# A change to a kernel

A Trainium2 kernel in raw Bass. Each change is traced through the code before it is run; then its result is given, and at the end why.

## The inputs

The reference program's inputs, by name, type and shape:

~~~text
L0_attn_x: float32 [8, 1024, 256]
L0_attn_w_attn: float32 [256, 768]
L0_attn_w_proj: float32 [256, 256]
L0_ffn_router_weight: float32 [64, 256]
L0_ffn_expert_bias: float32 [64]
L0_ffn_w1: float32 [64, 256, 128]
L0_ffn_w2: float32 [64, 128, 256]
L0_ffn_sw1: float32 [512, 256]
L0_ffn_sw2: float32 [256, 512]
L1_attn_W_qkv: float32 [256, 768]
L1_attn_b_qkv: float32 [768]
L1_attn_W_out: float32 [256, 256]
L1_attn_b_out: float32 [256]
L1_ffn_router_w: float32 [256, 8]
L1_ffn_router_bias: float32 []
L1_ffn_gate_w: float32 [8, 256, 128]
L1_ffn_up_w: float32 [8, 256, 128]
L1_ffn_down_w: float32 [8, 128, 256]
L1_ffn_s_gate_w: float32 [256, 512]
L1_ffn_s_up_w: float32 [256, 512]
L1_ffn_s_down_w: float32 [512, 256]
~~~

## The kernel

This version passes the check below. Parts that the changes do not touch are left out, as marked.

~~~python
import concourse.bass as bass
from concourse import mybir
from contextlib import ExitStack
fp32 = mybir.dt.float32
f32r = mybir.dt.float32r
bf16 = mybir.dt.bfloat16
i32 = mybir.dt.int32
ALU = mybir.AluOpType
ACT = mybir.ActivationFunctionType
AX = mybir.AxisListType
B, T, C = 8, 1024, 256
N = B * T
NH, HD = 16, 16
P = 128
KC = C // P
BLK = 512
TPB = BLK // P
GH = 4
NG = NH // GH
VW = HD + 1
KB = T // P
E0, K0, F0, SF0 = 64, 6, 128, 512
CAP = 2 * ((512 * K0 + E0 - 1) // E0)
E1, K1, F1, SF1 = 8, 4, 128, 512
XW = C + E0
PACK = 4
WORD = 2 ** PACK
EPS = 1e-5
def take(eng, *pairs):
    for sem, n in pairs:
        eng.sem_inc(sem, -n)
# ... lines 32 to 34 left out
    def sb(self, name, shape, dt=fp32):
        return self.ctx.enter_context(self.nc.sbuf_tensor(f"{self.name}_{name}", shape, dt))
    def ps(self, name, shape, dt=fp32):
        return self.ctx.enter_context(self.nc.psum_tensor(f"{self.name}_{name}", shape, dt))
    def sem(self, name):
        self.sems.append(self.nc.alloc_semaphore(f"{self.name}_{name}"))
        return self.sems[-1]
# ... lines 42 to 47 left out
def pipeline(e, stages, depth, peeled=0):
    start, last = depth // 2, 2 * B - 1
# ... lines 50 to 60 left out
def phase_qkv(nc, x_d, w_d, qh_d, ql_d, kh_d, kl_d, v_d):
    with Phase(nc, "qkv") as ph:
        wf = ph.sb("wf", [P, KC, 3 * C])
        wh = ph.sb("wh", [P, KC, 3 * C], f32r)
        wl = ph.sb("wl", [P, KC, 3 * C], f32r)
        ident = ph.sb("ident", [P, P])
# ... lines 67 to 72 left out
        xn = ph.sb("xn", [P, TPB, C])
        xh = ph.sb("xh", [P, 2, KC, BLK], f32r)
        xl = ph.sb("xl", [P, 2, KC, BLK], f32r)
        oh = ph.sb("oh", [P, 2, 4, BLK], f32r)
        ol = ph.sb("ol", [P, 2, 4, BLK], f32r)
        vo = ph.sb("vo", [P, 2, NG, TPB, GH * VW])
        t_ps = ph.ps("t_ps", [P, KC, BLK])
        qk = ph.ps("qk", [P, 4, BLK])
        vp = ph.ps("vp", [P, TPB, C])
        w_loaded = ph.sem("w_loaded")
        pe_consts = ph.sem("pe_consts")
        ones_ready = ph.sem("ones_ready")
# ... lines 85 to 92 left out
        xh_ready = ph.sem("xh_ready")
        xl_ready = ph.sem("xl_ready")
        qk_ready = ph.sem("qk_ready")
        oh_ready = ph.sem("oh_ready")
        ol_ready = ph.sem("ol_ready")
        v_ready = ph.sem("v_ready")
        vo_ready = ph.sem("vo_ready")
        qk_read = ph.sem("qk_read")
        v_read = ph.sem("v_read")
# ... lines 102 to 107 left out
        def in_order(a):
            return a.rearrange("p (t q) -> p q t", t=TPB)
        with nc.Block() as block:
# ... lines 111 to 209 left out
            def _(e):
# ... lines 211 to 213 left out
                def stages(a, b):
                    if b is not None:
                        j = b[1]
                        e.wait_ge(xl_ready, 1)
                        for c in range(4):
                            e.wait_ge(qk_read, c + 1)
                            cols = slice(c * P, (c + 1) * P)
                            product(e, qk[:, c], (lambda k: wh[:, k, cols], lambda k: wl[:, k, cols]),
                                    (lambda k: xh[:, j, k], lambda k: xl[:, j, k]), KC).then_inc(qk_ready, 1)
# ... lines 223 to 230 left out
                    if b is not None:
                        e.wait_ge(v_read, 1)
                        for t in range(TPB):
                            cols = slice(t * P, (t + 1) * P)
                            i = product(e, vp[:, t], (lambda k: xh[:, j, k, cols], lambda k: xl[:, j, k, cols]),
                                        (lambda k: wh[:, k, 2 * C:3 * C], lambda k: wl[:, k, 2 * C:3 * C]), KC)
                        i.then_inc(v_ready, 1)
                        take(e, (v_read, 1))
                pipeline(e, stages, 2)
def phase_softmax_attention(nc, qh_d, ql_d, kh_d, kl_d, v_d, o_d, zeroed):
# ... lines 241 to 246 left out
    with Phase(nc, "att") as ph:
# ... lines 248 to 328 left out
        with nc.Block() as block:
            @block.sync
            def _(e):
                def load(g, j):
# ... lines 333 to 338 left out
                    e.dma_start(vs[:, j, :, 0:GH * VW], v_rows[g]).then_inc(stack_loaded[j], 16)
# ... lines 340 to 409 left out
            def _(e):
# ... lines 411 to 414 left out
                e.memset(vs[:, :, :, GH * VW:].rearrange("p j k c -> p (j k) c"), 0.0).then_inc(consts_pe, 1)
# ... lines 416 to 419 left out
                with e.Fori(0, G):
                    for n in range(NPC):
# ... lines 422 to 424 left out
                        if h == q // 4:
                            e.tensor_tensor_reduce(kept[:, n % MBUF, 0:w], m_ps[:, n % MBUF, 0:w], causal[:, BLK - w:], 1.0,
                                                   -3e38, ALU.add, ALU.max, mx[:, h, at, q:q + 1]).then_inc(m_free, 1)
# ... lines 428 to 436 left out
            def _(e):
                def maxima():
                    e.wait_ge(maxt_ready, 1)
                    e.activation(nmt[:], e_ps[0:32, 0, 1, BLK - P:BLK], ACT.Copy, scale=-1.0).then_inc(nmt_ready, 1)
                    take(e, (maxt_ready, 1))
                def outputs(h, products_done):
                    e.wait_ge(pv_done, products_done)
                    e.wait_ge(ot_stored[h], 16)
                    e.activation(ot[:, h], o_ps[:], ACT.Copy).then_inc(ot_ready, 1)
# ... lines 446 to 582 left out
        self.eng, self.sem, self.n = eng, sem, 0
# ... lines 584 to 601 left out
    step(e.affine_select(out=ident[:], in_=ident[:], compare_op=ALU.not_equal, fill=1.0, base=0,
                         pattern=[[-1, ident.shape[0]]], channel_multiplier=1))
def split_weights(e, step, wf, wh, wl):
    step(e.tensor_copy(wh[:], wf[:]))
    step(e.tensor_tensor(wl[:], wf[:], wh[:].bitcast(fp32), ALU.subtract))
def parts3(ah, al, bh, bl):
    return ((ah, bh), (ah, bl), (al, bh))
def product(e, out, lhs, rhs, n_k, first=True, last=True, **kw):
    terms = [(a(k), b(k)) for k in range(n_k) for a, b in parts3(lhs[0], lhs[1], rhs[0], rhs[1])]
    for n, (a, b) in enumerate(terms):
        i = e.matmul(out, a, b, start=first and n == 0, stop=last and n == len(terms) - 1, **kw)
    return i
def variance(e, step, src, st, mv, ve, var_ready):
# ... lines 615 to 620 left out
    e.tensor_scalar(ve[:], mv[:, :, 1], EPS, None, ALU.add).then_inc(var_ready, 1)
def scaling(e, mv, rs, nmr, rstd_ready, signal):
    e.wait_ge(rstd_ready, 1)
    e.scalar_tensor_tensor(nmr[:], mv[:, :, 0], -1.0, rs[:], ALU.mult, ALU.mult).then_inc(signal, 1)
    take(e, (rstd_ready, 1))
def phase_project_route(nc, layer, o_d, rden_d, x_d, wp_d, rw_d, rb_d, yb_d, xo_d, xh_d, xl_d, xg_d, rt_d):
    E, K, NB = (E0, K0, E0) if layer == 0 else (E1, K1, 1)
    with Phase(nc, f"prj{layer}") as ph:
        wf = ph.sb("wf", [P, KC, C + E])
        wh = ph.sb("wh", [P, KC, C + E], f32r)
        wl = ph.sb("wl", [P, KC, C + E], f32r)
        rbias = ph.sb("rbias", [P, NB])
        ident = ph.sb("ident", [P, P])
# ... lines 634 to 648 left out
        xn = ph.sb("xn", [P, 2, TPB, XW])
        xh = ph.sb("xh", [P, 2, KC, BLK], f32r)
        xl = ph.sb("xl", [P, 2, KC, BLK], f32r)
        sc = ph.sb("sc", [P, 2, TPB, E])
        sb = ph.sb("sb", [P, TPB, E + 8 - K])
# ... lines 654 to 660 left out
        t_ps = ph.ps("t_ps", [P, KC, BLK])
# ... lines 662 to 672 left out
        w_loaded = ph.sem("w_loaded")
        pe_consts = ph.sem("pe_consts")
# ... lines 675 to 697 left out
        xh_ready = ph.sem("xh_ready")
        xl_ready = ph.sem("xl_ready")
# ... lines 700 to 721 left out
        with nc.Block() as block:
            @block.sync
            def _(e):
                def load_o(b, j):
                    for k in range(KC):
                        heads = o_heads[b, j, k]
                        e.dma_start(o[:, j, k], heads[:, 0:HD]).then_inc(o_loaded[j], 16)
# ... lines 729 to 732 left out
                def stages(a, b, c, d):
# ... lines 734 to 740 left out
                    if d is not None:
                        j = d[1]
                        e.wait_ge(xhl_relayed, 1)
                        e.dma_start(turned(xh_d)[d[0], j], xh[:, j].bitcast(fp32)).then_inc(x_stored[j], 16)
                        e.dma_start(turned(xl_d)[d[0], j], xl[:, j].bitcast(fp32)).then_inc(x_stored[j], 16)
# ... lines 746 to 751 left out
                    if d is not None:
# ... lines 753 to 755 left out
                        if layer == 0:
                            e.wait_ge(weights_ready, 1)
                            e.dma_start(tiles(xg_d[0:N])[d[0], d[1]], xn[:, d[1]]).then_inc(r_stored[d[1]], 16)
                            take(e, (weights_ready, 1))
                for b in range(B):
                    e.dma_start(den[:, b], den_rows[b, HD]).then_inc(den_loaded[min(b, 1)], 16)
                e.dma_start(wf[:, :, 0:C], wp_d).then_inc(w_loaded, 16)
                e.dma_start(wf[:, :, C:C + E], rw_d).then_inc(w_loaded, 16)
                e.dma_start(rbias[:], rb_d.rearrange("(o n) -> o n", o=1).broadcast_to((P, NB))).then_inc(w_loaded, 16)
                if layer == 1:
                    e.dma_start(ybias[:], yb_d.rearrange("(o n) -> o n", o=1).broadcast_to((P, C))
                                ).then_inc(w_loaded, 16)
# ... lines 768 to 780 left out
            def _(e):
# ... lines 782 to 789 left out
                e.sem_inc(pe_consts, 1)
                step.close()
                def stages(a, b, c, d):
# ... lines 793 to 796 left out
                    if b is not None:
# ... lines 798 to 803 left out
                        e.tensor_tensor(xo[:, j], x[:, j], yn[:], ALU.add).then_inc(xo_ready, 1)
# ... lines 805 to 807 left out
            def _(e):
# ... lines 809 to 813 left out
                e.wait_ge(w_loaded, 48 if layer == 0 else 64)
# ... lines 815 to 817 left out
                e.sem_inc(pe_consts, 1)
# ... lines 819 to 830 left out
                def divide(j):
                    e.wait_ge(o_loaded[j], 4 * 16)
                    e.tensor_tensor(att[:], o[:, j], rden[:, j], ALU.mult).then_inc(att_ready, 1)
# ... lines 834 to 870 left out
                def stages(a, b, c, d):
# ... lines 872 to 885 left out
                    if a is not None:
                        e.wait_ge(ah_ready, 1)
                        e.tensor_tensor(al[:], att[:], ah[:].bitcast(fp32), ALU.subtract).then_inc(al_ready, 1)
                        take(e, (ah_ready, 1))
                    if c is not None:
                        e.wait_ge(xh_ready, 1)
                        e.tensor_tensor(xl[:, c[1]], t_ps[:], xh[:, c[1]].bitcast(fp32), ALU.subtract
                                        ).then_inc(xl_ready, 1)
# ... lines 894 to 899 left out
            def _(e):
# ... lines 901 to 904 left out
                def stages(a, b, c, d):
# ... lines 906 to 922 left out
                    if a is not None:
                        e.wait_ge(att_ready, 1)
                        e.sem_inc(o_free, 1)
                        e.activation(ah[:], att[:], ACT.Copy).then_inc(ah_ready, 1)
# ... lines 927 to 936 left out
                    if c is not None:
                        e.wait_ge(x_stored[c[1]], X_STORES)
                        e.wait_ge(xn_turned, 1)
                        e.activation(xh[:, c[1]], t_ps[:], ACT.Copy).then_inc(xh_ready, 1)
                        take(e, (x_stored[c[1]], X_STORES), (xn_turned, 1))
                    if d is not None:
                        e.wait_ge(choice_turned, 1)
                        e.activation(rt[:, d[1]], r_ps[:], ACT.Copy).then_inc(rt_ready, 1)
# ... lines 945 to 951 left out
            def _(e):
                e.wait_ge(pe_consts, 2)
# ... lines 954 to 960 left out
                def stages(a, b, c, d):
                    if b is not None:
                        e.wait_ge(al_ready, 1)
                        e.wait_ge(y_free, 1)
                        for t in range(TPB):
                            cols = slice(t * P, (t + 1) * P)
# ... lines 967 to 970 left out
                    if d is not None:
                        e.wait_ge(xl_ready, 1)
                        e.sem_inc(xhl_relayed, 1)
                        for t in range(TPB):
                            cols = slice(t * P, (t + 1) * P)
# ... lines 976 to 979 left out
                    if c is not None:
                        turn(xn[:, c[1]], xn_ready).then_inc(xn_turned, 1)
                        take(e, (xn_ready, TPB))
                    if d is not None:
                        e.wait_ge(choice_ready, 1)
                        for t in range(TPB):
                            cols = slice(t * (P // PACK), (t + 1) * (P // PACK))
# ... lines 987 to 991 left out
def phase_shared_and_experts(nc, xh_d, xl_d, s1_d, s2_d, mt_d, sh_d, acc0_d, acc1_d, xg_d, w1_d, w2_d):
# ... lines 993 to 1014 left out
    with Phase(nc, "moe") as ph:
# ... lines 1016 to 1021 left out
        xh = ph.sb("xh", [P, 2, KC, BLK], f32r)
        xl = ph.sb("xl", [P, 2, KC, BLK], f32r)
# ... lines 1024 to 1032 left out
        both = ph.sb("both", [E0, 2, CAP])
# ... lines 1034 to 1039 left out
        ident = ph.sb("ident", [P, P])
# ... lines 1041 to 1049 left out
        t_ps = ph.ps("t_ps", [P, 2, KC, CAP])
# ... lines 1051 to 1053 left out
        w_loaded = [ph.sem(f"w_loaded{n}") for n in range(2)]
# ... lines 1055 to 1089 left out
        with nc.Block() as block:
            @block.sync
            def _(e):
                def load(m):
                    b, j = m // 2, m % 2
                    e.dma_start(xh[:, j].bitcast(fp32), turned(xh_d)[b, j]).then_inc(loaded[j], 16)
                    e.dma_start(xl[:, j].bitcast(fp32), turned(xl_d)[b, j]).then_inc(loaded[j], 16)
# ... lines 1097 to 1109 left out
                e.dma_start(w1f[:], s1_d).then_inc(w_loaded[0], 16)
                load(0)
                e.wait_ge(choice_loaded, 32)
                e.wait_ge(w_loaded[0], 16)
                e.dma_start(w2f[:], s2_d).then_inc(w_loaded[1], 16)
# ... lines 1115 to 1133 left out
            def _(e):
# ... lines 1135 to 1160 left out
                for n in range(PAIRS):
                    if n + 2 < PAIRS:
                        gather(n + 2)
                    for j in range(2):
# ... lines 1165 to 1168 left out
                        e.indirect_dma_start(accs[j], bass.IndirectOffsetOnAxis(ap=slots[:, expert:expert + 1], axis=0),
                                             y[:, expert % NW], None, compute_op=ALU.add).then_inc(added[j], 16)
# ... lines 1171 to 1173 left out
            def _(e):
# ... lines 1175 to 1182 left out
                def unpack():
                    step(e.tensor_scalar(group[:], first[:], 1.0 / WORD, -(WORD - 1) / (2.0 * WORD), ALU.mult, ALU.add))
                    step(e.tensor_scalar(group[:], group[:], 2.0 ** 23, -2.0 ** 23, ALU.add, ALU.add))
                    step(e.scalar_tensor_tensor(left[:], group[:], -float(WORD), first[:], ALU.mult, ALU.add))
                    step(e.tensor_scalar(group[:], group[:], float(PACK), None, ALU.mult))
                    for i in range(PACK):
                        weight = float(2 ** (PACK - 1 - i))
                        step(e.tensor_scalar(bit[:], left[:], weight, None, ALU.is_ge))
                        step(e.scalar_tensor_tensor(token[:, :, i], group[:], -float(i), bit[:], ALU.add, ALU.mult))
                        step(e.scalar_tensor_tensor(left[:], bit[:], -weight, left[:], ALU.mult, ALU.add))
                def split(n, high, low, full):
                    e.wait_ge(w_high, n + 1)
                    step(e.tensor_tensor(low[:], full[:], high[:].bitcast(fp32), ALU.subtract))
# ... lines 1196 to 1204 left out
                step(e.tensor_scalar(first[:], val[0:E0], 0.0, float(WORD * GROUPS), ALU.is_gt, ALU.mult))
                step(e.tensor_tensor(both[:, 0], val[0:E0], first[:], ALU.add))
# ... lines 1207 to 1213 left out
                step(e.tensor_tensor(left[:], left[:], slot_no[:], ALU.mult))
                step(e.tensor_scalar(first[:], first[:], -1.0, float(N), ALU.mult, ALU.add))
                e.tensor_tensor(first[:], first[:], left[:], ALU.add).then_inc(list_ready, 1)
                e.wait_ge(list_turned, 1)
                e.tensor_copy(slots[:], i_ps).then_inc(slots_ready, 1)
                def low(k):
                    kind, m, f = piece(k)
                    if kind == "hidden" and m >= ON_POOL:
                        e.wait_ge(gelu_done, NF * m + f + 1)
                        e.tensor_tensor(hl[:, m % 2, f], hg[:, m % 2, f], hh[:, m % 2, f].bitcast(fp32), ALU.subtract
                                        ).then_inc(dve_low, 1)
                for n in range(PAIRS):
                    ks = pieces(n)
                    e.wait_ge(x_turned, n + 1)
                    e.tensor_copy(xt[:].rearrange("p j k c -> p (j k c)"), t_ps[:].rearrange("p j k c -> p (j k c)")
# ... lines 1229 to 1233 left out
                    for j in range(2):
                        e.wait_ge(ey_ready, n + 1)
                        expert = 2 * n + j
                        e.tensor_scalar(y[:, expert % NW], ey_ps[:, j], xs[:, expert % NW, C + expert:C + expert + 1],
                                        None, ALU.mult).then_inc(scaled, 1)
# ... lines 1239 to 1241 left out
            def _(e):
                for i in range(2):
                    e.dma_start(bits[i * E0:(i + 1) * E0], mt_d[:, i * GROUPS:(i + 1) * GROUPS]).then_inc(choice_loaded, 16)
                for n, (high, full) in enumerate(((w1h, w1f), (w2h, w2f))):
                    e.wait_ge(w_loaded[n], 16)
                    e.activation(high[:], full[:], ACT.Copy).then_inc(w_high, 1)
# ... lines 1248 to 1251 left out
                def follow(k):
# ... lines 1253 to 1258 left out
                    elif part % 2:
# ... lines 1260 to 1262 left out
                        e.activation(out[:, m % 2, part - 1:part + 1], y_ps[:, part - 1:part + 1], ACT.Copy
# ... lines 1264 to 1274 left out
            def _(e):
                def hidden(m, f):
# ... lines 1277 to 1281 left out
                    cols = slice(f * P, (f + 1) * P)
                    product(e, h_ps[:, n % HB], (lambda k: w1h[:, k, cols], lambda k: w1l[:, k, cols]),
                            (lambda k: xh[:, m % 2, k], lambda k: xl[:, m % 2, k]), KC).then_inc(h_ready, 1)
                def output(m, t):
# ... lines 1286 to 1292 left out
                    cols = slice(t * P, (t + 1) * P)
                    product(e, y_ps[:, t], (lambda k: hh[:, m % 2, k, cols], lambda k: hl[:, m % 2, k, cols]),
# ... lines 1295 to 1308 left out
                e.transpose(i_ps, first[:], ident[0:E0, 0:E0]).then_inc(list_turned, 1)
                e.wait_ge(slots_ready, 1)
                for n in range(PAIRS):
                    ks = pieces(n)
                    e.wait_ge(gathered[n % SETS], 32 * (n // SETS + 1))
                    for j in range(2):
                        for k in range(KC):
                            i = e.transpose(t_ps[:, j, k], xs[:, (2 * n + j) % NW, k * P:(k + 1) * P],
                                            ident[0:CAP, 0:CAP])
# ... lines 1318 to 1333 left out
                    for k in ks[2:]:
                        shared(k)
def phase_linear_qkv(nc, x1_d, sh_d, acc0_d, acc1_d, w_d, bqk_d, bv_d, x2_d, fq_d, fk_d, fkt_d, v_d):
    FE = 1e-4
    with Phase(nc, "lqk") as ph:
        wf = ph.sb("wf", [P, KC, 3 * C])
        wh = ph.sb("wh", [P, KC, 3 * C], f32r)
# ... lines 1341 to 1347 stand in the diff
        a0 = ph.sb("a0", [P, 2, TPB, C])
        a1 = ph.sb("a1", [P, 2, TPB, C])
        a2 = ph.sb("a2", [P, 2, TPB, C])
        x2 = ph.sb("x2", [P, 2, TPB, C])
        yn = ph.sb("yn", [P, TPB, C])
        st = ph.sb("st", [P, 2, TPB, 6])
        mv = ph.sb("mv", [P, 2, TPB, 2])
        ve = ph.sb("ve", [P, 2, TPB])
        rs = ph.sb("rs", [P, 2, TPB])
        nmr = ph.sb("nmr", [P, 2, TPB])
        xn = ph.sb("xn", [P, TPB, C])
        xh = ph.sb("xh", [P, 2, KC, BLK], f32r)
        xl = ph.sb("xl", [P, 2, KC, BLK], f32r)
        ex = ph.sb("ex", [P, 4, BLK])
        phi = ph.sb("phi", [P, 2, 4, BLK])
        kt = ph.sb("kt", [P, 2, 2, TPB, P])
        vo = ph.sb("vo", [P, 2, 2, TPB, NH // 2 * VW])
        t_ps = ph.ps("t_ps", [P, 2, BLK])
        qk = ph.ps("qk", [P, 4, BLK])
        vp = ph.ps("vp", [P, TPB, C])
        w_loaded = ph.sem("w_loaded")
        pe_consts = ph.sem("pe_consts")
        ones_ready = ph.sem("ones_ready")
# ... lines 1371 to 1377 left out
        yvar_ready = ph.sem("yvar_ready")
        yrstd_ready = ph.sem("yrstd_ready")
        y_scale = ph.sem("y_scale")
        yn_ready = ph.sem("yn_ready")
        xvar_ready = ph.sem("xvar_ready")
        xrstd_ready = ph.sem("xrstd_ready")
        x_scale = ph.sem("x_scale")
        xn_ready = ph.sem("xn_ready")
        xn_turned = ph.sem("xn_turned")
        xh_ready = ph.sem("xh_ready")
        xl_ready = ph.sem("xl_ready")
        qk_ready = ph.sem("qk_ready")
        exp_ready = ph.sem("exp_ready")
        phi_done = ph.sem("phi_done")
        k_turned = ph.sem("k_turned")
        kt_ready = ph.sem("kt_ready")
        v_ready = ph.sem("v_ready")
        vo_ready = ph.sem("vo_ready")
        x2_stored = [ph.sem(f"x2_stored{j}") for j in range(2)]
        stored = [ph.sem(f"stored{j}") for j in range(2)]
        STORES = 16 * (1 + 2 + 1)
        def tiles(d):
            return d.rearrange("(b j p t) c -> b j p (t c)", j=2, t=TPB, p=P)
        def turned(d):
            return d.rearrange("(b c p) (j t) -> b j p c t", b=B, p=P, j=2)
        kt_v = fkt_d.rearrange("(b f j p t) c -> b j p f (t c)", b=B, f=2, j=2, t=TPB)
        v_v = v_d.rearrange("(b f j p t) c -> b j p f (t c)", b=B, f=2, j=2, t=TPB)
        def in_order(a):
            return a.rearrange("p (t q) -> p q t", t=TPB)
        def flat(a):
            return a.rearrange("p t c -> p (t c)")
        with nc.Block() as block:
            @block.sync
            def _(e):
# ... lines 1412 to 1416 left out
                def stages(a, b, c):
                    if b is not None:
                        j = b[1]
                        e.wait_ge(inputs_used, 1)
                        e.dma_start(tiles(x2_d)[b[0], j], flat(x2[:, j])).then_inc(x2_stored[j], 16)
                        if not final(b):
                            load(b[0] + 1, j)
                        take(e, (inputs_used, 1))
                    if c is not None:
                        j = c[1]
                        e.wait_ge(vo_ready, 1)
                        e.dma_start(v_v[c[0], j], vo[:, j].rearrange("p f t c -> p f (t c)")).then_inc(stored[j], 16)
                        e.wait_ge(kt_ready, 1)
                        for d, k in ((fq_d, 0), (fk_d, 2)):
                            e.dma_start(turned(d)[c[0], j], phi[:, j, k:k + 2]).then_inc(stored[j], 16)
                        e.dma_start(kt_v[c[0], j], kt[:, j].rearrange("p f t c -> p f (t c)")).then_inc(stored[j], 16)
# ... lines 1433 to 1439 stand in the diff
            @block.gpsimd
            def _(e):
                step = Chain(e, pool_chain)
                identity(e, step, ident)
                step(e.memset(mhalf[:], -0.5))
                e.sem_inc(pe_consts, 1)
                step(e.memset(vo[:].rearrange("p j f t (h d) -> p (j f t h) d", d=VW)[:, :, HD:VW], 1.0))
                e.sem_inc(ones_ready, 1)
                step.close()
                def stages(a, b, c):
                    if a is not None:
                        j = a[1]
                        e.wait_ge(a_loaded[j], 48)
                        step(e.tensor_tensor(a0[:, j], a0[:, j], a1[:, j], ALU.add))
                        e.tensor_tensor(a0[:, j], a0[:, j], a2[:, j], ALU.add).then_inc(sum_ready, 1)
# ... lines 1455 to 1464 left out
                pipeline(e, stages, 3)
            @block.vector
            def _(e):
                step = Chain(e, dve_chain)
                e.wait_ge(w_loaded, 48)
                step(e.tensor_scalar(wf[:, :, 0:C], wf[:, :, 0:C], HD ** -0.5, None, ALU.mult))
                step(e.tensor_scalar(bqk[:, 0:2], bqk[:, 0:2], HD ** -0.5, None, ALU.mult))
# ... lines 1472 to 1479 stand in the diff
                        j = b[1]
                        e.wait_ge(x_loaded[j], 16)
                        e.wait_ge(yn_ready, 1)
                        step(e.tensor_tensor(x2[:, j], x1[:, j], yn[:], ALU.add))
                        e.sem_inc(inputs_used, 1)
                        variance(e, step, x2[:, j], st[:, 1], mv[:, 1], ve[:, 1], xvar_ready)
# ... lines 1486 to 1491 left out
                        scaling(e, mv[:, 1], rs[:, 1], nmr[:, 1], xrstd_ready, x_scale)
                    if a is not None:
                        scaling(e, mv[:, 0], rs[:, 0], nmr[:, 0], yrstd_ready, y_scale)
                    if c is not None:
                        j = c[1]
                        for half in (slice(0, 2), slice(2, 4)):
# ... lines 1498 to 1515 stand in the diff
                                        ).then_inc(xl_ready, 1)
                        take(e, (xh_ready, 1))
                    step.close()
                pipeline(e, stages, 3)
# ... lines 1520 to 1525 stand in the diff
                def exponential(k):
                    e.wait_ge(qk_ready, k + 1)
                    e.activation(ex[:, k], qk[:, k], ACT.Exp, bias=bqk[:, k:k + 1]).then_inc(exp_ready, 1)
                def stages(a, b, c):
                    if c is not None:
                        e.wait_ge(stored[c[1]], STORES)
# ... lines 1532 to 1534 left out
                    if b is not None:
                        e.wait_ge(x_scale, 1)
                        for t in range(TPB):
                            e.activation(xn[:, t], x2[:, b[1], t], ACT.Identity, bias=nmr[:, 1, t:t + 1],
# ... lines 1539 to 1547 left out
                        for t in range(TPB):
                            i = e.activation(yn[:, t], a0[:, j, t], ACT.Identity, bias=nmr[:, 0, t:t + 1],
                                             scale=rs[:, 0, t:t + 1])
                        i.then_inc(yn_ready, 1)
                        take(e, (x2_stored[j], 16), (y_scale, 1))
                    if b is not None:
                        e.wait_ge(xn_turned, 1)
# ... lines 1555 to 1564 stand in the diff
                    e.wait_ge(stored[j], STORES)
            @block.tensor
            def _(e):
                e.wait_ge(pe_consts, 2)
                def stages(a, b, c):
                    if c is not None:
                        j = c[1]
                        e.wait_ge(xl_ready, 1)
# ... lines 1573 to 1579 stand in the diff
                            e.wait_ge(xn_ready, t + 1)
                            for k in range(KC):
                                i = e.transpose(t_ps[:, k, t * P:(t + 1) * P], xn[:, t, k * P:(k + 1) * P], ident[:])
                        i.then_inc(xn_turned, 1)
                        take(e, (xn_ready, TPB))
# ... lines 1585 to 1592 stand in the diff
                            e.wait_ge(xl_ready, 1)
                        e.wait_ge(phi_done, 4)
                        for f in range(2):
                            for t in range(TPB):
                                i = e.transpose(t_ps[:, f, t * P:(t + 1) * P],
                                                phi[:, c[1], 2 + f].rearrange("p (q t) -> p t q", t=TPB)[:, t], ident[:])
                        i.then_inc(k_turned, 1)
                        take(e, (phi_done, 4))
                pipeline(e, stages, 3)
def phase_linear_attention(nc, fq_d, fk_d, fkt_d, v_d, o_d):
    G, F, R, S = 2 * B, 8, 4, 2
    NBUF = 4
    RT, ST = P // R, P // S
    with Phase(nc, "lin") as ph:
# ... lines 1607 to 1610 left out
        vs = ph.sb("vs", [P, NBUF, KB, F * VW])
# ... lines 1612 to 1619 left out
        s_ps = ph.ps("s_ps", [P, F, VW])
# ... lines 1621 to 1642 left out
        with nc.Block() as block:
# ... lines 1644 to 1666 left out
            def _(e):
                step = Chain(e, pool_chain)
                step(e.memset(own[:], 1.0))
                step(e.affine_select(out=own[:], in_=own[:], compare_op=ALU.is_ge, fill=0.0, base=0,
                                     pattern=[[-HD, F]], channel_multiplier=1))
                step(e.affine_select(out=own[:], in_=own[:], compare_op=ALU.is_ge, fill=0.0, base=HD - 1,
                                     pattern=[[HD, F]], channel_multiplier=-1))
# ... lines 1674 to 1688 left out
            def _(e):
# ... lines 1690 to 1693 left out
                def low_masks(n):
                    e.wait_ge(a_low, n + 1)
                    e.tensor_tensor(am[:, n % 2, 0:F // 2].rearrange("p (r h) q -> p r h q", h=2),
                                    a_ps[:, 0:2, 0:2 * P].rearrange("p r (h q) -> p r h q", h=2),
                                    tri[:].unsqueeze(1).unsqueeze(1).broadcast_to((P, 2, 2, P)), ALU.mult
                                    ).then_inc(low_masked, 1)
                def group(par, more):
                    for c in range(KB):
                        if c + 1 < KB or more:
                            low_masks(c + 1)
                        if c < KB - 1:
                            e.wait_ge(s_ready, c + 1)
                            e.tensor_tensor(state[:, par, :, 0:VW], s_ps[:], own[:].unsqueeze(2)
                                            .broadcast_to((P, F, VW)), ALU.mult).then_inc(state_ready, 1)
# ... lines 1708 to 1717 left out
            def _(e):
                def expand(j, n, half):
                    cols = slice(half * BLK, (half + 1) * BLK)
                    i = e.activation(qx[:, j, n, cols], fq[:, j, cols], ACT.Copy, scale=side[:, n:n + 1])
                    if (n, half) == (1, 1):
                        i.then_inc(qx_ready, 1)
                def outputs(h):
                    e.wait_ge(ot_stored[h], 16)
                    take(e, (ot_stored[h], 16))
                    for s in range(S):
                        e.wait_ge(o_ready, s + 1)
                        e.activation(ot[:, h, s], o_ps[:, s], ACT.Copy).then_inc(ot_ready, 1)
                    take(e, (o_ready, S))
                def group(j, first, more):
                    for c in range(KB):
                        e.wait_ge(a_high, c + 1)
                        e.activation(am[:, c % 2, F // 2:].rearrange("p (r h) q -> p r h q", h=2),
                                     a_ps[:, 2:4, 0:2 * P].rearrange("p r (h q) -> p r h q", h=2), ACT.Copy
# ... lines 1736 to 1764 left out
            def _(e):
                def chunk_scores(j, c, seen):
                    cols = slice(c * P, (c + 1) * P)
# ... lines 1768 to 1774 left out
                def chunk_outputs(j, c):
                    par = j % 2
                    cols = slice(c * P, (c + 1) * P)
# ... lines 1778 to 1787 left out
                    if c < KB - 1:
                        e.matmul(s_ps[:].rearrange("p h d -> p (h d)"), kt[:, j, c], vs[:, j, c], start=c == 0,
                                 stop=True, skip_group_check=True).then_inc(s_ready, 1)
# ... lines 1791 to 1823 left out
def phase_project_ffn(nc, o_d, rden_d, x_d, wp_d, rw_d, rb_d, yb_d, x3_d, wt_d, weights, out_d):
    E, K = E1, K1
# ... lines 1826 to 1828 left out
    with Phase(nc, "fin") as ph:
# ... lines 1830 to 1836 left out
        wh = ph.sb("wh", [P, KC, C + E], f32r)
        wl = ph.sb("wl", [P, KC, C + E], f32r)
# ... lines 1839 to 1841 left out
        ident = ph.sb("ident", [P, P])
# ... lines 1843 to 1852 left out
        xh = ph.sb("xh", [P, 2, KC, BLK], f32r)
        xl = ph.sb("xl", [P, 2, KC, BLK], f32r)
# ... lines 1855 to 1867 left out
        sb = ph.sb("sb", [P, TPB, E + 8 - K])
# ... lines 1869 to 1885 left out
        w_loaded = ph.sem("w_loaded")
        pe_consts = ph.sem("pe_consts")
# ... lines 1888 to 1911 left out
        xh_ready = ph.sem("xh_ready")
        xl_ready = ph.sem("xl_ready")
# ... lines 1914 to 1956 left out
        with nc.Block() as block:
            @block.sync
            def _(e):
                def load_o(b, j):
                    for k in range(KC):
                        heads = o_heads[b, j, k]
                        e.dma_start(o[:, k], heads[:, 0:HD]).then_inc(o_loaded, 16)
# ... lines 1964 to 2008 left out
                e.dma_start(den[:, 0], den_rows[0, HD]).then_inc(den_loaded[0], 16)
                e.dma_start(wf[:, :, 0:C], wp_d).then_inc(w_loaded, 16)
                e.dma_start(wf[:, :, C:C + E], rw_d).then_inc(w_loaded, 16)
                e.dma_start(rbias[:], rb_d.rearrange("(o n) -> o n", o=1).broadcast_to((P, 1))).then_inc(w_loaded, 16)
                e.dma_start(ybias[:], yb_d.rearrange("(o n) -> o n", o=1).broadcast_to((P, C))).then_inc(w_loaded, 16)
# ... lines 2014 to 2018 left out
                for b in range(1, B):
                    e.dma_start(den[:, b], den_rows[b, HD]).then_inc(den_loaded[1], 16)
# ... lines 2021 to 2040 left out
            def _(e):
# ... lines 2042 to 2044 left out
                e.sem_inc(pe_consts, 1)
# ... lines 2046 to 2066 left out
            def _(e):
# ... lines 2068 to 2072 left out
                def divide():
                    e.wait_ge(o_loaded, 4 * 16)
                    e.tensor_tensor(att, o[:], rden[:], ALU.mult).then_inc(att_ready, 1)
                    take(e, (o_loaded, 4 * 16))
                def attended_low():
                    e.wait_ge(ah_ready, 1)
                    e.tensor_tensor(al[:], att, ah[:].bitcast(fp32), ALU.subtract).then_inc(al_ready, 1)
# ... lines 2080 to 2093 left out
                def normal_low(j):
                    e.wait_ge(xh_ready, 1)
                    e.tensor_tensor(xl[:, j], w_ps[:], xh[:, j].bitcast(fp32), ALU.subtract).then_inc(xl_ready, 1)
# ... lines 2097 to 2127 left out
                def split(n):
                    e.wait_ge(high_ready, n + 1)
                    e.tensor_tensor(fl[n][:], raw[:, n], fh[n][:].bitcast(fp32), ALU.subtract).then_inc(low_ready, 1)
# ... lines 2131 to 2162 left out
                def result():
                    e.wait_ge(x3_loaded, 16)
                    e.wait_ge(fn_ready, 1)
                    e.tensor_tensor(yf, yf, x3[:], ALU.add).then_inc(out_ready, 1)
# ... lines 2167 to 2189 left out
                e.wait_ge(w_loaded, 64)
# ... lines 2191 to 2195 left out
                e.sem_inc(pe_consts, 1)
# ... lines 2197 to 2225 left out
            def _(e):
                def attended_high():
                    e.wait_ge(att_ready, 1)
                    e.sem_inc(o_free, 1)
                    e.activation(ah[:], att, ACT.Copy).then_inc(ah_ready, 1)
# ... lines 2231 to 2244 left out
                def normal_high(j):
                    e.wait_ge(xn_turned, 1)
                    e.activation(xh[:, j], w_ps[:], ACT.Copy).then_inc(xh_ready, 1)
# ... lines 2248 to 2252 left out
                def routed():
                    e.wait_ge(choice_turned, 1)
                    e.activation(rt[:], r_ps, ACT.Copy).then_inc(rt_ready, 1)
                    take(e, (choice_turned, 1))
                def split(n):
                    e.wait_ge(raw_loaded[n], 32)
                    e.activation(fh[n][:], raw[:, n], ACT.Copy).then_inc(high_ready, 1)
                def copy_result():
                    e.wait_ge(out_stored, 16)
                    e.wait_ge(f_ready, 1)
                    e.activation(yf, f_ps[:], ACT.Copy).then_inc(f_copied, 1)
# ... lines 2264 to 2272 left out
                def body(b, j, prev, back, front):
                    for c in range(NCH):
# ... lines 2275 to 2281 left out
                        e.activation(hh[:, c % 3], hid[:, c % 2], ACT.Copy).then_inc(hh_ready, 1)
# ... lines 2283 to 2315 left out
            def _(e):
                def project():
# ... lines 2318 to 2320 left out
                    for t in range(TPB):
                        cols = slice(t * P, (t + 1) * P)
# ... lines 2323 to 2333 left out
                def logit_product(j):
                    e.wait_ge(xl_ready, 1)
                    for t in range(TPB):
                        cols = slice(t * P, (t + 1) * P)
                        for k in range(KC):
                            e.matmul(l_ps[:, t], xh[:, j, k, cols], wr[:, k], start=k == 0, stop=False,
                                     skip_group_check=True)
# ... lines 2341 to 2350 left out
                def gate_up(j, c):
                    e.wait_ge(gu_free, c + 1)
                    cols = slice(block_of(c) * P, (block_of(c) + 1) * P)
                    for ps, n, ready in ((g_ps, 0, g_ready), (u_ps, 1, u_ready)):
                        product(e, ps[:, c % 2], (lambda k: fh[n][:, k, cols], lambda k: fl[n][:, k, cols]),
                                (lambda k: xh[:, j, k], lambda k: xl[:, j, k]), KC).then_inc(ready, 1)
                def down_product(c, wait):
# ... lines 2358 to 2361 left out
                    for t in range(TPB):
                        cols = slice(t * P, (t + 1) * P)
# ... lines 2364 to 2387 left out
                e.wait_ge(pe_consts, 2)
# ... lines 2389 to 2474 left out
~~~

## The check

Each version is built for the chip and then run in the instruction-level simulator with its race detector on. The run must end, and the outputs must be finite and agree with the reference within bounds. A version can fail by a data race, a semaphore race, a deadlock, NaN or inf, wrong values, a read of memory that it has not written, or a refusal by the build. The simulator fills memory that was never written with NaN and refuses most reads of bytes that still belong to an earlier tile. The race detector takes semaphore waits and drains, with what follows from them, as order. Queue order serves between TensorE's matmuls and transposes, except in the row-tile case below; on another engine it does not order a compute instruction's write after an earlier compute instruction's read, whatever the distance. It also counts as data races, when nothing orders them, two engines on one PSUM bank and 32-partition quadrant, reads included; two matmuls from different row tiles of one tiling mode into one bank and quadrant; and two Pool instructions in which different Q7 cores both read or both write the same 16 partitions, the cores being counted from each operand's start partition. A wait on an engine's compute instruction covers its earlier compute instructions. Most reads of SBUF or PSUM bytes last written under another tensor's name are refused, padding included.

## Change 1, to the kernel above

~~~diff
--- before.py
+++ after.py
@@ -1341,7 +1341,11 @@
         wl = ph.sb("wl", [P, KC, 3 * C], f32r)
         bqk = ph.sb("bqk", [P, 4])
         bqk1 = ph.sb("bqk1", [P, 4])
-        bv = ph.sb("bv", [P, C])
+        bv = ph.sb("bv", [1, C])
+        bvh = ph.sb("bvh", [1, C], f32r)
+        bvl = ph.sb("bvl", [1, C], f32r)
+        onef = ph.sb("onef", [1, P])
+        one = ph.sb("one", [1, P], f32r)
         ident = ph.sb("ident", [P, P])
         mhalf = ph.sb("mhalf", [P, TPB])
         x1 = ph.sb("x1", [P, 2, TPB, C])
@@ -1433,7 +1437,7 @@
                         take(e, (vo_ready, 1), (kt_ready, 1))
                 e.dma_start(wf[:], w_d).then_inc(w_loaded, 16)
                 e.dma_start(bqk[:], bqk_d).then_inc(w_loaded, 16)
-                e.dma_start(bv[:], bv_d.rearrange("(o n) -> o n", o=1).broadcast_to((P, C))).then_inc(w_loaded, 16)
+                e.dma_start(bv[:], bv_d.rearrange("(o n) -> o n", o=1)).then_inc(w_loaded, 16)
                 for j in range(2):
                     load(0, j)
                 pipeline(e, stages, 3, peeled=1)
@@ -1472,8 +1476,10 @@
                 step(e.tensor_scalar(bqk1[:], bqk[:], 1.0 + FE, None, ALU.add))
                 e.sem_inc(bias_ready, 1)
                 split_weights(e, step, wf, wh, wl)
+                split_weights(e, step, bv, bvh, bvl)
+                step(e.memset(onef[:], 1.0))
+                step(e.tensor_copy(one[:], onef[:]))
                 e.sem_inc(pe_consts, 1)
-                e.wait_ge(ones_ready, 1)
                 step.close()
                 def stages(a, b, c):
                     if b is not None:
@@ -1498,18 +1504,9 @@
                             e.wait_ge(exp_ready, half.stop)
                             step(e.tensor_scalar(ex[:, half], ex[:, half], 1.0, FE, ALU.min, ALU.add))
                             for k in range(half.start, half.stop):
-                                e.scalar_tensor_tensor(phi[:, j, k].rearrange("p (q t) -> p q t", t=TPB),
-                                                       in_order(qk[:, k]), bqk1[:, k:k + 1], in_order(ex[:, k]),
-                                                       ALU.add, ALU.max).then_inc(phi_done, 1)
-                        e.wait_ge(v_ready, 1)
-                        for f in range(2):
-                            cols = slice(f * P, (f + 1) * P)
-                            i = e.tensor_tensor(vo[:, j, f].rearrange("p t (h d) -> p t h d", d=VW)[:, :, :, 0:HD],
-                                                vp[:, :, cols].rearrange("p t (h d) -> p t h d", d=HD),
-                                                bv[:, cols].rearrange("p (h d) -> p h d", d=HD).unsqueeze(1)
-                                                .broadcast_to((P, TPB, NH // 2, HD)), ALU.add)
-                        i.then_inc(vo_ready, 1)
-                        take(e, (exp_ready, 4), (v_ready, 1))
+                                e.scalar_tensor_tensor(phi[:, j, k], qk[:, k], bqk1[:, k:k + 1], ex[:, k], ALU.add,
+                                                       ALU.max).then_inc(phi_done, 1)
+                        take(e, (exp_ready, 4))
                     if b is not None:
                         e.wait_ge(xh_ready, 1)
                         e.tensor_tensor(xl[:, b[1]], t_ps[:], xh[:, b[1]].bitcast(fp32), ALU.subtract
@@ -1520,6 +1517,7 @@
             @block.scalar
             def _(e):
                 e.wait_ge(bias_ready, 1)
+                e.wait_ge(ones_ready, 1)
                 for j in range(2):
                     e.sem_inc(x2_stored[j], 16)
                     e.sem_inc(stored[j], STORES)
@@ -1555,10 +1553,16 @@
                         e.activation(xh[:, b[1]], t_ps[:], ACT.Copy).then_inc(xh_ready, 1)
                         take(e, (xn_turned, 1))
                     if c is not None:
+                        e.wait_ge(v_ready, 1)
+                        for f in range(2):
+                            cols = slice(f * P, (f + 1) * P)
+                            i = e.activation(vo[:, c[1], f].rearrange("p t (h d) -> p t h d", d=VW)[:, :, :, 0:HD],
+                                             vp[:, :, cols].rearrange("p t (h d) -> p t h d", d=HD), ACT.Copy)
+                        i.then_inc(vo_ready, 1)
                         e.wait_ge(k_turned, 1)
                         e.activation(kt[:, c[1]], t_ps[:].rearrange("p f (t c) -> p f t c", t=TPB), ACT.Copy
                                      ).then_inc(kt_ready, 1)
-                        take(e, (qk_ready, 4), (k_turned, 1))
+                        take(e, (qk_ready, 4), (v_ready, 1), (k_turned, 1))
                 pipeline(e, stages, 3)
                 for j in range(2):
                     e.wait_ge(x2_stored[j], 16)
@@ -1573,7 +1577,8 @@
                         for k in range(4):
                             cols = slice(k * P, (k + 1) * P)
                             product(e, qk[:, k], (lambda k: wh[:, k, cols], lambda k: wl[:, k, cols]),
-                                    (lambda k: xh[:, j, k], lambda k: xl[:, j, k]), KC).then_inc(qk_ready, 1)
+                                    (lambda k: in_order(xh[:, j, k]), lambda k: in_order(xl[:, j, k])), KC
+                                    ).then_inc(qk_ready, 1)
                         take(e, (xl_ready, 1))
                     if b is not None:
                         for t in range(TPB):
@@ -1585,8 +1590,10 @@
                     if c is not None:
                         for t in range(TPB):
                             cols = slice(t * P, (t + 1) * P)
-                            i = product(e, vp[:, t], (lambda k: xh[:, j, k, cols], lambda k: xl[:, j, k, cols]),
-                                        (lambda k: wh[:, k, 2 * C:3 * C], lambda k: wl[:, k, 2 * C:3 * C]), KC)
+                            product(e, vp[:, t], (lambda k: xh[:, j, k, cols], lambda k: xl[:, j, k, cols]),
+                                    (lambda k: wh[:, k, 2 * C:3 * C], lambda k: wl[:, k, 2 * C:3 * C]), KC, last=False)
+                            e.matmul(vp[:, t], one[:], bvh[:], start=False, stop=False)
+                            i = e.matmul(vp[:, t], one[:], bvl[:], start=False, stop=True)
                         i.then_inc(v_ready, 1)
                     if c is not None:
                         if b is not None:
~~~

### Trace

1. The diff, in order.
- Buffers: `bv` shrinks from [P, C] to [1, C]. New are `bvh`, `bvl` ([1, C], f32r), `onef` [1, P] and `one` [1, P] f32r.
- Sync: the `bv` DMA loses its broadcast and still increments `w_loaded` by 16.
- Vector preamble: `bv` is split, `onef` is set, `one` is copied, and the `ones_ready` wait goes.
- Vector stage c: `phi` is computed flat. The `vo` add and the `v_ready` wait and take go.
- Scalar preamble: it waits on `ones_ready`.
- Scalar stage c: it waits on `v_ready`, copies `vp` to `vo`, increments `vo_ready` and takes `v_ready`.
- Tensor, `qk` product: the moving operand is now `in_order(xh[:, j, k])` and its low part.
- Tensor, `vp` product: `last=False`, then two K=1 matmuls add `bvh` and `bvl`.

2. Are the bias bytes there when TensorE reads them? The vector engine waits for `w_loaded` 48, which is three DMAs of 16: `wf`, `bqk`, `bv`. `split_weights(e, step, bv, bvh, bvl)` writes all C elements of both parts on partition 0. `onef` is memset and `one` is copied from it, each through `step`. `e.sem_inc(pe_consts, 1)` follows, and TensorE waits for `pe_consts` 2. Every new name is written over its full shape before use. The body of `Chain` is left out, but the same `step`, then `sem_inc` form carried `wh` and `wl`.

3. Is the K=1 matmul legal and right? `one` [1, 128] as stationary gives 128 output rows, and `bvh` [1, 256] gives 256 columns. The output `vp[:, t]` is 1 KiB per partition, half a bank. Both operands start at partition 0 in SBUF, both are f32r, and the output is in PSUM. The sum adds bvh + bvl to every row, the old broadcast bias. All matmuls start at row 0, so no two different row tiles of one mode meet in the bank.

4. Do the flags keep the sums? `vp` is 4 KiB, two banks, with t = 0, 1 in the first. The product for t = 0 starts with `start=True`, its six terms run, then two bias terms with `start=False`, the last with `stop=True`. Only then does t = 1 start and clear the bank's bits. The Trainium skill's PSUM page says that this clears bits, not data, and t = 0 adds nothing afterwards. Closed.

5. Does the column order survive? Formerly `phi` position 4q + t held `qk` column 128t + q. Now the moving operand visits x column 128t + q as its (4q + t)-th, so `qk`, `ex` and `phi` all share that order. For q = 1, t = 2: `phi` position 6 comes from x column 257, in both versions. The K transposes read `phi` by "p (q t) -> p t q" as before. The output is 512 columns, one bank. The `v` product keeps its own slices `cols`.

6. The ones column of `vo`: Pool writes column HD once and then increments `ones_ready`. Scalar waits for it before any `vo_ready`. Sync's DMA waits for `vo_ready`, so the store follows both writers. Scalar waits `stored[c[1]]` STORES at the head of stage c, so the previous store of that `vo` half is finished as well.

7. Can the new wait order deadlock? Scalar in one trip: exponentials 0 and 1, `xn`, exponentials 2 and 3, `yn`, `xh`, then `v_ready`, then `k_turned`. TensorE in one trip: `qk`, `xn` transposes, `vp`, then `xl_ready` and `phi_done`, then the K transposes. `vp` needs nothing from the late scalar part, and `xl_ready` needs only `xh_ready`. No cycle appears.

8. The removed reader carried an order. Which TensorE wait covered reads of `vp` before? On VectorE the `vo` add stood before `xl` in the same trip. TensorE's next stage c begins with `e.wait_ge(xl_ready, 1)`. A wait on an engine's compute instruction covers its earlier compute instructions, so every `vp` read was finished before the next `vp` write, including in the final trip.

9. Which wait covers the new reader? Scalar reads `vp` after its `xh` activation in the same trip. The `xl_ready` chain goes scalar `xh` -> `xh_ready` -> vector `xl` -> `xl_ready`, and `xh` is earlier than the `vp` copy. So `xl_ready` does not cover the copy. Question: does something else in the next trip?

10. Middle trip, with c = 7, b = 8, after the trip with c = 6. TensorE does `qk`, then stage b: `e.wait_ge(xn_ready, t + 1)`. Scalar produces `xn` for b = 8 after it has issued the c = 6 copy and the `kt` copy. That wait covers the earlier scalar instructions, so the write to `vp` for c = 7 follows the read for c = 6. The steady state closes.

11. Last trip. With 16 tiles and three stages, the drain has (b = 15, c = 14), then (b = None, c = 15). The body of `pipeline` is partly left out, but each tile passes stage b a trip before stage c, and the code itself tests `if b is not None` inside c. In the last trip TensorE executes `e.wait_ge(xl_ready, 1)`, satisfied by the `xl` of tile 15 made in the previous trip, then four `qk` products. Stage b is skipped, so there is no `xn_ready` wait. The next instruction is the `vp` product for tile 15.

12. Can an earlier TensorE wait cover scalar's copy for tile 14? In the previous trip TensorE's last wait is `phi_done` 4, which follows `exp_ready` 4, produced by scalar in that trip, before its copy. The `k_turned` increment goes from TensorE to scalar, not back. The new trip's `phi_done` wait, which would cover the copy through the new exponentials, stands after the `vp` products. Nothing is left that orders scalar's read of `vp` for tile 14 before TensorE's write for tile 15.

13. Does the time taken by the `qk` products help? It may keep the values right in the simulator, but the detector takes only waits and drains, with what follows from them. The two engines also meet in the same banks and quadrants, which the PSUM page of the Trainium skill calls a collision.

14. The `v_ready` counter has the same gap: the tile 15 increment is not ordered after scalar's wait for tile 14. That increment sits on the last `vp` matmul, later than the first `vp` write, so the memory conflict is met first.

15. `t_ps` in the last trip: the K transposes wait for `phi_done` 4, which follows exponentials issued after the tile 14 `kt` copy. `qk` reads by VectorE and ScalarE are covered by the previous `phi_done`. Both close.

16. Weighing: bias data, order of columns, flags and stores hold. The fault is the missing order in the drain trip between the scalar copy out of `vp` and the next TensorE write, absent on every schedule. The semaphore gap comes after it. A builder objection to the three-dimensional moving operand is a small remaining risk. The forecast is a data race on `vp`.

Verdict before the run: it fails with a data race (chance of passing: 6 in 100).

### Result

The version failed with a data race.

~~~text
PsumBankConflict: PSUM bank conflict (core 0): PE WRITE(lqk_vp) and the earlier Activation READ(lqk_vp) both use PSUM bank 6, partitions 0-31, and nothing orders them: the earlier instruction is Activation instruction #1519 and engine PE is only synchronized with Activation instructions through #1517.
Prior Instruction I-9264 : ACT Activation out=[dt.float32@lqk_vo_set+544:[[2176, 128], [17, 32], [1, 16]]] in=[dt.float32@lqk_vp_set+128:[[1024, 128], [256, 4], [1, 128]], 0, 1, 0] func=ActivationFunctionType.Copy  update:S[lqk_vo_ready]++1
Current Instruction I-9587 :  PE Matmult out=[dt.float32@lqk_vp_set:[[1024, 128], [1, 256]]] in=[dt.float32r@lqk_wh_set+512:[[1536, 128], [1, 256]], dt.float32r@lqk_xh_set+1024:[[2048, 128], [1, 128]]] start_tensor_calc=True stop_tensor_calc=False tile_size=(128, 128) tile_position=(0, 0) 
~~~

## Trying a fix

Steps 11 and 12 found it. Activation #1519, reading `lqk_vp_set+128`, is the f = 1 copy of tile 14; the PE write from `lqk_xh_set+1024` opens tile 15. PE is synchronized only through #1517. A repair must put `phi_done` 4 before the first `vp` write.

~~~diff
--- before.py
+++ after.py
@@ -1589,4 +1589,5 @@
                         take(e, (xn_ready, TPB))
                     if c is not None:
+                        e.wait_ge(phi_done, 4)
                         for t in range(TPB):
                             cols = slice(t * P, (t + 1) * P)
@@ -1599,5 +1600,4 @@
                         if b is not None:
                             e.wait_ge(xl_ready, 1)
-                        e.wait_ge(phi_done, 4)
                         for f in range(2):
                             for t in range(TPB):
~~~

Each `phi` follows `exp_ready`, and the new exponentials follow the previous `vp` copy on ScalarE, so the moved wait orders both the write and the next `v_ready` increment. The printed path to `phi` needs `qk`, not `vp`, so a deadlock is unlikely. The wait still precedes the K transposes and its take. Wrong values from the reordered `qk` columns or the bias matmuls remain a small risk, since the run stopped before the comparison. Chance of passing: 90 in 100.

The patched version passed the check.

The run confirms that, with `e.wait_ge(phi_done, 4)` before the `vp` products, the check finds no race, deadlock or wrong value; on a chip the patched version was not run. The patch cures the fault. "must put `phi_done` 4" is too strong: a semaphore raised after ScalarE's copies would also do. That each trip's exponentials precede its own copies and follow those of the trip before rests on left-out calls. Given up is the overlap of `vp` products with `phi`.

## Why change 1 failed

The check decides it: only semaphore waits and drains, with what follows from them, order two engines, so intervening `qk` products do not count. Before the change VectorE's add preceded `xl`, so `xl_ready` covered it. The Trainium skill's PSUM page makes a real overlap an error with bad data. Whether the 24 `qk` matmuls in between prevent one on the chip is unclear and was not run.

The trace in hindsight. The forecast was right, and by the real cause; steps 9 to 12 decided it. Step 11 rested on the partly omitted body of `pipeline`, and step 2 on the omitted `Chain`.

Step 14, repeated in step 16, is too strict. An increment is also safe when it follows the increments that the wait counted. TensorE makes both `v_ready` increments, tile 15's after tile 14's, so that counter did not race and needed no repair. Only the memory conflict did.

The failing run settled step 16's doubt about the three-dimensional moving operand, since the kernel was built and simulated. The patched version's pass bears out the column order and the bias sums of steps 3 to 5.

To carry over. When the reader of a reused buffer moves to another engine, or past the instruction whose semaphore the writer awaits, check again what orders it before the next write, above all in drain trips where a stage and its waits are skipped.
